# A change to a kernel

A Trainium2 kernel in raw Bass. Each change is traced through the code before it is run; then its result is given, and at the end why.

## The inputs

The reference program's inputs, by name, type and shape:

~~~text
x: float32 [4, 512, 512]
ctx_2048: float32 [4, 512, 512]
L0_ffn_attn_norm_w: float32 [512]
L0_ffn_q_w: float32 [2048, 512]
L0_ffn_k_w: float32 [512, 512]
L0_ffn_v_w: float32 [512, 512]
L0_ffn_o_w: float32 [512, 2048]
L0_ffn_q_norm_w: float32 [128]
L0_ffn_k_norm_w: float32 [128]
L0_ffn_ffn_norm_w: float32 [512]
L0_ffn_gate_w: float32 [8, 512]
L0_ffn_wg: float32 [8, 352, 512]
L0_ffn_wu: float32 [8, 352, 512]
L0_ffn_wd: float32 [8, 512, 352]
~~~

## The kernel

This version passes the check below. Parts that the changes do not touch are left out, as marked.

~~~python
import concourse.bass as bass
from concourse import mybir
from contextlib import ExitStack
F32 = mybir.dt.float32
F32R = mybir.dt.float32r
BF16 = mybir.dt.bfloat16
U32 = mybir.dt.uint32
I32 = mybir.dt.int32
ALU = mybir.AluOpType
ACT = mybir.ActivationFunctionType
AX = mybir.AxisListType
B, S, D = 4, 512, 512
P = 128
NT = B * S // P
TT = S // P
KC = D // P
HD = 128
HQ, HKV = 16, 4
G = HQ // HKV
E, I = 8, 352
# ... lines 21 to 29 left out
ROW = D + 3
RMS, W1, W2 = D, D + 1, D + 2
class Steps:
    def __init__(self, engine, sem, base=0):
        self.engine, self.sem, self.base, self.n = engine, sem, base, 0
    def done(self, ins):
        self.n += 1
        ins.then_inc(self.sem, 1)
    def wait(self):
        self.engine.wait_ge(self.sem, self.base + self.n)
    def chain(self, ins):
        self.done(ins)
        self.wait()
def rsqrt(nc, chain, out, x, t, u):
    chain(nc.vector.tensor_scalar(u.bitcast(U32), x.bitcast(U32), 1, None, ALU.logical_shift_right))
    chain(nc.vector.tensor_scalar(out.bitcast(I32), u.bitcast(I32), -1.0, RSQRT_MAGIC, ALU.mult, ALU.add))
# ... lines 46 to 49 left out
def build(nc, x, ctxT, w_attn, wqkvo, qn, kn, cos, sin, w_ffn, gate, wexp, ident_d, mask_d, dispf_d, disph_d, out):
    with ExitStack() as ctx:
        ident = ctx.enter_context(nc.sbuf_tensor("ident", [P, P], F32))
        logits = ctx.enter_context(nc.sbuf_tensor("logits", [P, NT, E], F32))
        wx_dram = nc.dram_tensor("wx_scratch", (E, 2, P, ECOLS), F32, kind="Internal").ap()
        row_dram = nc.dram_tensor("row_scratch", (B * S, ROW), F32, kind="Internal").ap()
        wcolf, extra = ctx.enter_context(nc.sbuf_tensor("wcolf", [P, KC], F32)), ctx.enter_context(nc.sbuf_tensor("extra", [P, NT, 3], F32))
        last_acc = ctx.enter_context(nc.sbuf_tensor("last_acc", [P, TT, D], F32))
# ... lines 58 to 61 left out
        ecum = ctx.enter_context(nc.sbuf_tensor("ecum", [P, E], I32))
        gu_in, dn_in = ([ctx.enter_context(nc.semaphore(f"{n}{i}")) for i in range(RING_WE)] for n in ("gu_in", "dn_in"))
        def load_expert(sp, e, down):
            for a in range(2):
                at = (e % RING_WE * 2 + a) * ECOLS
                if down:
                    sp.dma_start(we[:, at + KC * GU:at + ECOLS].bitcast(F32), wx_dram[e, a, :, KC * GU:ECOLS]).then_inc(dn_in[e % RING_WE], 16)
                else:
                    sp.dma_start(we[:, at:at + KC * GU].bitcast(F32), wx_dram[e, a, :, 0:KC * GU]).then_inc(gu_in[e % RING_WE], 16)
        idg, ids, eoff, eneed = (ctx.enter_context(nc.sbuf_tensor(n, [P, NTP], I32)) for n in ("idg", "ids", "eoff", "eneed"))
        first, second = (ctx.enter_context(nc.sbuf_tensor(n, [P, NTP], F32)) for n in ("first", "second"))
        xg = [ctx.enter_context(nc.sbuf_tensor(f"xg{i}", [P, ROW], F32)) for i in range(NG)]
        x_in = [ctx.enter_context(nc.semaphore(f"xg_in{i}")) for i in range(NG)]
        moe(nc, dispf_d, disph_d, load_expert, we, gu_in, dn_in, ident, logits, idg, ids, first, second, eoff, eneed, ecum, extra, xg, x_in, last_acc,
# ... lines 76 to 134 left out
ECOLS = KC * GU + IC * D
PIECES = [(k * GU + u * I, I, k) for k in range(KC) for u in range(2)] + [(KC * GU + n * IP, IP, None) for n in range(IC * D // IP)]
NPIECE = E * len(PIECES)
RING_E = 2
NIT = B * HKV
# ... lines 140 to 143 left out
RAW = ([("q", j, c) for j in range(3) for c in range(6)] + [("o", 0, c) for c in range(G)] + [("q", 3, c) for c in range(6)]
# ... lines 145 to 148 left out
def need(engine, sem, count):
    if count > 0:
        engine.wait_ge(sem, count)
def units(it, h, place):
    b, g = divmod(it, HKV)
    slot = (h, place)
    if b + 1 < B:
# ... lines 156 to 158 left out
    for kind, i in FILL.get(slot, ()):
        if (kind != "o" or it) and (it + 1 < NIT or kind in "ou"):
            yield kind, i
    if b + 1 < B:
# ... lines 163 to 173 left out
def mixer(nc, x, ctxT, w_attn, wqkvo, wexp, wx_dram, qn, kn, cos, sin, w_ffn, gate_d, ident_d, mask_d, ident, logits, wcolf, extra, last_acc,
          x2_saved, hid_added, row_dram, out):
    with ExitStack() as ctx:
        def sb(name, shape, dt=F32):
            return ctx.enter_context(nc.sbuf_tensor(name, shape, dt))
        def sem(name):
            return ctx.enter_context(nc.semaphore(name))
        NCH, QKV = 10, 6
        R = G * HD + HD
# ... lines 183 to 185 left out
        QS = [S - j * P for j in range(TT)]
        PT_AT = [sum(QS[:j]) for j in range(TT)]
        ws_dram = nc.dram_tensor("ws_scratch", (HKV, 2, P, NCH * CH), F32, kind="Internal").ap()
        identb, mask, mask_sb = sb("identb", [P, P], BF16), sb("mask", [P, P], BF16), sb("mask_sb", [P, P])
        tab = {(n, f): sb(f"tab_{n}_{f}", [P, TT, HD]) for n in "qk" for f in "cs"}
        wcol, gate = sb("wcol", [P, KC]), sb("gate", [P, KC, E])
        r2, hms = sb("r2", [P, NT]), sb("hms", [P, NT])
        acc = [last_acc] + [sb(f"acc{i}", [P, TT, D]) for i in range(1, RING_X)]
# ... lines 194 to 197 left out
        hT = [sb(f"hT_{n}", [P, KC, S], F32R) for n in ("hi", "lo")]
        rot = [sb(f"rot{i}", [P, R]) for i in range(2)]
        r = sb("r", [P, TT, R])
        qT = [sb(f"qT_{n}", [P, G, S], F32R) for n in ("hi", "lo")]
        kT = [[sb(f"kT{i}_{n}", [P, S], F32R) for n in ("hi", "lo")] for i in range(2)]
# ... lines 203 to 205 left out
        aT = [sb(f"aT_{n}", [P, RING_A, S], F32R) for n in ("hi", "lo")]
# ... lines 207 to 211 left out
        cb = sb("cb", [P, KC, S])
        camax, camaxall, cinv, cscale = (sb(n, [P, NB]) for n in ("camax", "camaxall", "cinv", "cscale"))
        xw = [sb(f"xw{i}", [P, D]) for i in range(2)]
        xm = sb("xm", [P, D])
# ... lines 216 to 218 left out
        first_rows = [xw[0][:, :], xw[1][:, :], prob[0][:, 0:D], prob[0][:, D:2 * D]]
# ... lines 220 to 230 left out
        bank = [ctx.enter_context(nc.psum_tensor(f"bank{i}", [P, S], F32)) for i in range(8)]
# ... lines 232 to 283 left out
        def _(sp):
            def load_x(f):
# ... lines 286 to 290 left out
                for t in range(TT):
                    sp.dma_start(acc[f % RING_X][:, t, :], x[f * S + t * P:f * S + (t + 1) * P, :]).then_inc(x_in[t], 16)
# ... lines 293 to 297 left out
            def load_raw(n):
                kind, j, c = RAW[n]
# ... lines 300 to 305 left out
                sp.dma_start(stage[n % RING_W], wqkvo[j, c if kind == "q" else QKV + c, :, :]).then_inc(stage_in[n % RING_W], 16)
            def load_exp(m):
# ... lines 308 to 312 left out
                e, (at, cols, _) = m // len(PIECES), PIECES[m % len(PIECES)]
                sp.dma_start(stage[n % RING_W][:, 0:cols], wexp[e, :, at:at + cols]).then_inc(stage_in[n % RING_W], 16)
            def save_exp(m):
                e, (at, cols, _) = m // len(PIECES), PIECES[m % len(PIECES)]
                sp.wait_ge(exp_hi, m + 1)
                sp.dma_start(wx_dram[e, 0, :, at:at + cols], ehi[m % RING_E][:, 0:cols].bitcast(F32)).then_inc(ehi_saved[m % RING_E], 16)
                sp.wait_ge(exp_lo, m + 1)
                sp.dma_start(wx_dram[e, 1, :, at:at + cols], stage[(NRAW + m) % RING_W][:, 0:cols]).then_inc(elo_saved[(NRAW + m) % RING_W], 16)
# ... lines 321 to 345 left out
            def save_x1(f):
                for t in range(TT):
                    sp.wait_ge(x1_ready, TT * f + t + 1)
                    sp.dma_start(out[f * S + t * P:f * S + (t + 1) * P, :], acc[f % RING_X][:, t, :]).then_inc(x1_saved, 16)
            def save_x2(rb):
                sp.wait_ge(o_added, TT * HKV * (rb + 1))
                sp.dma_start(row_dram[rb * S:(rb + 1) * S, 0:D].rearrange("(t p) d -> p t d", p=P), acc[rb % RING_X][:, :, :]).then_inc(x2_saved, 16)
# ... lines 353 to 366 left out
            for it in range(NIT):
# ... lines 368 to 370 left out
                if g == 0 and 1 <= b and b + 1 < B:
# ... lines 372 to 386 left out
                for h in range(G):
                    for place in range(1, 4):
                        for kind, m in units(it, h, place):
                            if kind == "ew":
# ... lines 391 to 393 left out
                        if (h, place) == (0, 3) and g == 2 and b + 1 < B:
                            save_x1(b + 1)
                            if b + 2 < B:
# ... lines 397 to 408 left out
            save_x2(B - 1)
            sp.wait_ge(x1_saved, 16 * TT * B)
# ... lines 411 to 415 left out
        def _(pool):
# ... lines 417 to 419 left out
            def add_hidden(b):
                pool.wait_ge(x1_saved, 16 * TT * (b + 1))
                pool.wait_ge(o_added, TT * HKV * (b + 1))
                pool.dma_start(out[b * S:(b + 1) * S, :].rearrange("(t p) d -> p t d", p=P), acc[b % RING_X][:, :, :], accum_op=ALU.add).then_inc(hid_added, 16)
# ... lines 424 to 445 left out
            def normalise(it, h, q):
                pool.wait_ge(inverted, 16 * it + 4 * h + q + 1)
                p = prob[(G * it + h) % (LAG + 1)][:, P_AT[q]:P_AT[q] + KEYS[q]]
                nc.gpsimd.tensor_tensor(p, p, rtotal[:, 4 * h + q:4 * h + q + 1].broadcast_to([P, KEYS[q]]), ALU.mult).then_inc(prob_ready, 1)
            def tables():
# ... lines 451 to 460 left out
                for n in "qk":
                    for a in range(2):
                        sl = slice(a * H, (a + 1) * H)
                        other = hrow[n][:, 0:H] if a else wneg[n]
                        nc.gpsimd.tensor_tensor(tab[n, "c"][:, :, sl], c3, hrow[n][:, sl].unsqueeze(1).broadcast_to([P, TT, H]), ALU.mult).then_inc(table_step, 1)
                        nc.gpsimd.tensor_tensor(tab[n, "s"][:, :, sl], s3, other.unsqueeze(1).broadcast_to([P, TT, H]), ALU.mult).then_inc(table_step, 1)
# ... lines 467 to 472 left out
            for it in range(NIT):
# ... lines 474 to 477 left out
                for h in range(G):
                    normalise(it, h, 0)
                    normalise(it, h, 1)
                    for kind, i in units(it, h, 1):
                        if kind in work:
                            work[kind](i)
                    normalise(it, h, 2)
                    for place in (2, 3):
                        for kind, i in units(it, h, place):
                            if kind in work:
                                work[kind](i)
        @block.tensor
        def _(pe):
# ... lines 491 to 539 left out
            def last_transposes(t):
# ... lines 541 to 544 left out
                for k in range(KC):
                    last = nc.tensor.transpose(bank[AUX + t][:, k * P:(k + 1) * P], acc[(B - 1) % RING_X][:, t, k * P:(k + 1) * P], ident[:, :])
                last.then_inc(rt_done, 1)
            def last_route(t):
# ... lines 549 to 551 left out
                for k in range(KC):
                    last = nc.tensor.matmul(bank[PV][:, t * E:(t + 1) * E], r[:, t, k * P:(k + 1) * P], gate[:, k, :], start=(k == 0), stop=(k == KC - 1))
                last.then_inc(rl_done, 1)
            def route(rb, t):
                pe.wait_ge(tok_ready, TT * rb + t + 1)
                pe.wait_ge(gate_ready, 1)
                for k in range(KC):
                    last = nc.tensor.matmul(bank[AUX][:, 0:E], xT[:, k, :], gate[:, k, :], start=(k == 0), stop=(k == KC - 1))
# ... lines 560 to 582 left out
            def transpose_qk(j, i):
# ... lines 584 to 589 left out
                if i == 2 and j:
                    b, g = divmod(it, HKV)
                    if g == 1 and b + 1 < B:
                        pe.wait_ge(x1_ready, TT * (b + 1) + 3)
                    if g == 2 and b + 1 < B:
# ... lines 595 to 599 left out
                at = G * HD if i == 0 else (i - 1) * HD
                for t in range(TT):
                    last = nc.tensor.transpose(bank[TR[i]][:, t * P:(t + 1) * P], r[:, t, at:at + HD], ident[:, :])
# ... lines 603 to 620 left out
            def values(s, j):
# ... lines 622 to 627 left out
                nc.tensor.matmul(bank[PV][:, j * P:S], v[it % (LAG + 1)][:, j, :], pT[:, PT_AT[j]:PT_AT[j] + QS[j]],
# ... lines 629 to 659 left out
            for it in range(NIT):
# ... lines 661 to 665 left out
                def fill(h, place):
                    for kind, i in units(it, h, place):
                        if kind in work:
                            work[kind](i)
# ... lines 670 to 710 left out
        def _(act):
# ... lines 712 to 726 left out
            def dequantise_rows(f, t):
                act.wait_ge(xr_ready, TT * f + t + 1)
                row, back = (xw[t % 2], ascale[t % 2]) if f else (first_rows[t], ascale_all[:, t, :])
                for k in range(KC):
                    sl = slice(k * P, (k + 1) * P)
                    last = nc.scalar.activation(row[:, sl], row[:, sl], ACT.Copy, scale=back[:, k:k + 1])
                last.then_inc(xd_ready, 1)
            def copy_xT(f, t):
# ... lines 735 to 739 left out
                nc.scalar.activation(xT[:, :, :].rearrange("p k n -> p (k n)") if f else r[:, t, 0:D], tr_bank(f, t)[:, :], ACT.Copy).then_inc(xT_ready, 1)
# ... lines 741 to 787 left out
            def square_rows(rb, t):
                act.wait_ge(o_added, TT * (HKV * (rb + 1) - 1) + t + 1)
                act.wait_ge(xt_done, TT * min(rb + 3, B))
# ... lines 791 to 794 left out
            def last_copy(t):
                act.wait_ge(rt_done, NT - TT + t + 1)
                act.wait_ge(qk_tr, (G + 1) * NIT)
                nc.scalar.activation(r[:, t, 0:D], bank[AUX + t][:, :], ACT.Copy).then_inc(tok_ready, 1)
# ... lines 799 to 842 left out
            for dst, src in ((ident[:, :], ident_d), (wcol[:, :], w_attn), (cos_sb, cos), (sin_sb, sin),
                             (hrow["q"], qn.rearrange("(a d) -> a d", a=1).broadcast_to([P, HD])),
                             (hrow["k"], kn.rearrange("(a d) -> a d", a=1).broadcast_to([P, HD]))):
# ... lines 846 to 881 left out
            for it in range(NIT):
# ... lines 883 to 890 left out
                def fill(h, place):
                    for kind, i in units(it, h, place):
                        if kind in work:
                            work[kind](i)
# ... lines 895 to 915 left out
            square_rows(B - 1, 0)
            last_copy(0)
            square_rows(B - 1, 1)
            last_copy(1)
            square_rows(B - 1, 2)
            square_rows(B - 1, 3)
# ... lines 922 to 924 left out
        def _(dve):
            own = Steps(dve, dve_own)
            def rows_stats(f, t):
                dve.wait_ge(x_in[t], 16 * (f + 1))
                own.done(nc.vector.bn_stats(stats[:, t, :], acc[f % RING_X][:, t, :]))
            def rows_norm(f):
                own.wait()
                for t in range(TT):
                    own.done(nc.vector.bn_aggr(mv[:, t, :], stats[:, t, :]))
                own.wait()
# ... lines 935 to 938 left out
            def row_scales(f, t):
# ... lines 940 to 945 left out
                own.done(nc.vector.tensor_scalar(ascale[t % 2][:, :], a, -1.0 / FP8_MAX, None, ALU.mult))
            def first_scales():
# ... lines 948 to 950 left out
                own.done(nc.vector.tensor_scalar(ascale_all[:, :, :], amax_all[:, :, :], -1.0 / FP8_MAX, None, ALU.mult))
            def first_row_maxima(t):
                dve.wait_ge(xhat_ready, t + 1)
                own.done(nc.vector.tensor_reduce(amax_all[:, t, :], first_rows[t].rearrange("p (k d) -> p k d", d=P), AX.X, ALU.max, apply_absolute_value=True))
# ... lines 955 to 958 left out
            def first_spread():
# ... lines 960 to 962 left out
                nc.vector.tensor_copy(cmb[:, :], cmx[:, :].broadcast_to([NB, P])).then_inc(cm_spread, 1)
# ... lines 964 to 996 left out
            def add_product(f, t):
# ... lines 998 to 1002 left out
                own.done(nc.vector.bn_stats(stats2[:, t, :], a))
            def sum_norm(f):
                own.wait()
                for t in range(TT):
                    own.done(nc.vector.bn_aggr(mv2[:, t, :], stats2[:, t, :]))
                own.wait()
# ... lines 1009 to 1015 left out
            def hidden_norm(f):
                rows = slice(f * TT, (f + 1) * TT)
                own.done(nc.vector.tensor_scalar(hms[:, rows], ms[:, :], 0.5e-6, None, ALU.mult))
                rsqrt(nc, own.chain, r2[:, rows], ms[:, :], t1[:, :], t2[:, :])
                dve.sem_inc(r2_ready, 1)
# ... lines 1021 to 1048 left out
            def route_norm(rb):
                dve.wait_ge(squared, TT * (rb + 1))
                rows = slice(rb * TT, (rb + 1) * TT)
                own.chain(nc.vector.tensor_scalar(rms_in[:, :], rms_in[:, :], 1.0 / D, 1e-6, ALU.mult, ALU.add))
                rsqrt(nc, own.chain, rms[:, rows], rms_in[:, :], t1[:, :], t2[:, :])
                dve.sem_inc(rms_ready, 1)
            def keep_logits(rb, t):
                n = TT * rb + t
                dve.wait_ge(rl_done, n + 1)
                nc.vector.tensor_scalar(logits[:, n, :], bank[AUX][:, 0:E], extra[:, n, 0:1], None, ALU.mult).then_inc(lg_ready, 1)
            def rotate(j, t, kv):
                n, at, heads, name = (kv_bank(j, t)[:, 0:HD], G * HD, 1, "k") if kv else (q_bank(j, t)[:, :], 0, G, "q")
# ... lines 1061 to 1073 left out
                o = r[:, t, at:at + heads * HD].rearrange("p (h d) -> p h d", h=heads)
                o2 = rot[t % 2][:, at:at + heads * HD].rearrange("p (h d) -> p h d", h=heads)
                c, s = tab[name, "c"][:, t, :], tab[name, "s"][:, t, :]
                nc.vector.tensor_tensor(o, src, c.unsqueeze(1).broadcast_to([P, heads, HD]), ALU.mult)
                nc.vector.tensor_tensor(o2[:, :, 0:H], src[:, :, H:HD], s[:, 0:H].unsqueeze(1).broadcast_to([P, heads, H]), ALU.mult)
                last = nc.vector.tensor_tensor(o2[:, :, H:HD], src[:, :, 0:H], s[:, H:HD].unsqueeze(1).broadcast_to([P, heads, H]), ALU.mult)
# ... lines 1080 to 1082 left out
            def start_norms(j):
                b = j // HKV
                flat, u = ssum[:, :, :].rearrange("p t h -> p (t h)"), n1[:, :]
                own.chain(nc.vector.scalar_tensor_tensor(ssum[:, :, :], ssum[:, :, :], 0.5 / HD,
                                                         hms[:, b * TT:(b + 1) * TT].unsqueeze(2).broadcast_to([P, TT, G + 1]), ALU.mult, ALU.add))
                own.chain(nc.vector.tensor_scalar(u.bitcast(U32), flat.bitcast(U32), 1, None, ALU.logical_shift_right))
                nc.vector.tensor_scalar(rn[:, :, :].rearrange("p t h -> p (t h)").bitcast(I32), u.bitcast(I32), -1.0,
                                        RSQRT_MAGIC - 2.0 ** 22, ALU.mult, ALU.add).then_inc(norm_seed, 1)
            def first_norms():
# ... lines 1092 to 1097 left out
                dve.sem_inc(norm_done, 1)
            def apply_norms(j):
# ... lines 1100 to 1102 left out
                nc.vector.tensor_tensor(k, k, rn[:, :, G:G + 1].broadcast_to([P, TT, HD]), ALU.mult).then_inc(k_ready, 1)
# ... lines 1104 to 1138 left out
            own.wait()
# ... lines 1140 to 1159 left out
            nc.vector.tensor_tensor(gate[:, :, :], gate[:, :, :], wcolf[:, :].unsqueeze(2).broadcast_to([P, KC, E]), ALU.mult).then_inc(gate_ready, 1)
# ... lines 1161 to 1173 left out
            for it in range(NIT):
# ... lines 1175 to 1177 left out
                        "n": lambda _: start_norms(it + 1), "m": lambda _: apply_norms(it + 1),
                        "xb": lambda t: rows_stats(b + 1, t), "xn": lambda _: rows_norm(b + 1), "xa": lambda t: row_scales(b + 1, t),
                        "xr": lambda t: round_rows(b + 1, t), "cm": lambda _: ctx_maxima(b + 1), "cs": lambda _: ctx_scales(b + 1),
                        "cr": lambda k: round_ctx(b + 1, k), "xp": lambda t: add_product(b + 1, t), "yn": lambda _: sum_norm(b + 1),
                        "yr": lambda _: hidden_norm(b + 1), "ht": lambda t: lo_h(b + 1, t),
                        "rn": lambda _: route_norm(b - 1), "rl": lambda t: keep_logits(b - 1, t),
                        "wq": lambda c: lo_qkv(it + 2, c), "wo": lambda c: lo_o(it - 1, c), "ew": lo_exp}
                def fill(h, place):
                    for kind, i in units(it, h, place):
                        if kind in work:
                            work[kind](i)
                for h in range(G):
                    s = G * it + h - LAG
                    maxima(it, h, 0)
                    maxima(it, h, 1)
                    invert(it, h, 0)
                    invert(it, h, 1)
                    maxima(it, h, 2)
                    fill(h, 1)
                    invert(it, h, 2)
                    maxima(it, h, 3)
                    fill(h, 2)
                    invert(it, h, 3)
                    if s >= 0:
                        lo_attn(s)
                    fill(h, 3)
            for s in range(G * NIT - LAG, G * NIT):
                lo_attn(s)
            for t in range(TT):
                add_output(NIT - 1, t)
            route_norm(B - 1)
            dve.wait_ge(rl_done, NT)
            nc.vector.tensor_tensor(logits[:, NT - TT:NT, :], bank[PV][:, 0:TT * E].rearrange("p (t e) -> p t e", e=E),
                                    rms[:, NT - TT:NT].unsqueeze(2).broadcast_to([P, TT, E]), ALU.mult).then_inc(lg_ready, TT)
            dve.wait_ge(lg_ready, NT)
NTILE = B * S * 2 // P + E - 1
NTP = 40
RING_WE = 4
# ... lines 1216 to 1222 stand in the diff
    with ExitStack() as ctx:
        def sb(name, shape, dt=F32):
            return ctx.enter_context(nc.sbuf_tensor(name, shape, dt))
        def sem(name):
            return ctx.enter_context(nc.semaphore(name))
        half, ws = [sb(f"half{i}", [P, 1]) for i in range(2)], [sb(f"ws{i}", [P, 1]) for i in range(2)]
        xT = [[sb(f"xT{i}_{n}", [P, KC, P], F32R) for i in range(2)] for n in ("hi", "lo")]
        sg = [sb(f"sg{i}", [P, I]) for i in range(2)]
        h = [sb(f"hh{i}", [P, IP]) for i in range(2)]
        hT = [[sb(f"hT2_{i}_{n}", [P, IC, P], F32R) for i in range(2)] for n in ("hi", "lo")]
        y = [sb(f"y{i}", [P, D]) for i in range(3)]
        xtr = ctx.enter_context(nc.psum_tensor("xtr", [P, D], F32))
# ... lines 1235 to 1241 stand in the diff
        half_ready, ws_ready = sem("half_ready"), sem("ws_ready")
        pos, tot, rps = gu[0][0][:, 0:E * NT], gu[0][1][:, 0:E], htr[:, 0:2 * NTP]
        JT = 2 * NT
        dispf, disph = sb("dispf", [P, DISPF_COLS]), sb("disph", [P, DISPH_COLS // 2])
        onesb = sb("onesb", [P, P], BF16)
        top, den = sb("rtop", [P, NT]), sb("den", [P, NT])
        best, key = [sb(f"best{c}", [P, NT]) for c in range(2)], sb("key", [P, NT])
        prob, rest, eq = sb("rprob", [P, NT, E]), sb("rest", [P, NT, E]), sb("eq", [P, NT, E])
        c1, c2 = sb("c1", [P, NT, E]), sb("c2", [P, NT, E])
        chT, incl, excl = sb("chT", [P, E * NT], BF16), sb("incl", [P, E * NT], BF16), sb("excl", [P, E * NT], BF16)
        nt, cum, base, one8 = sb("nt", [P, E]), sb("cum", [P, E]), sb("tbase", [P, E]), sb("one8", [P, E])
        slot = sb("slot", [P, E * NT])
        sl, hi = sb("sl", [P, JT]), sb("hi", [P, JT])
        hib, lob = sb("hib", [P, JT], BF16), sb("lob", [P, JT], BF16)
        spare = we[:, (RING_WE - 1) * 2 * ECOLS:RING_WE * 2 * ECOLS].bitcast(BF16)
        oh, iotas = (spare[:, i * P * JT:(i + 1) * P * JT].rearrange("p (q n) -> p q n", n=JT) for i in range(2))
        same = spare[:, 2 * P * JT:2 * P * JT + NTP * JT].rearrange("p (i n) -> p i n", n=JT)
        rhs = spare[:, 3 * P * JT:3 * P * JT + 2 * NTP * JT].rearrange("p (v i n) -> p v i n", i=NTP, n=JT)
        zrow = sb("zrow", [P, D])
# ... lines 1261 to 1274 stand in the diff
        def _(sp):
            def landed(e, down):
                sp.wait_ge((dn_in if down else gu_in)[e % RING_WE], 32 * (e // RING_WE + 1))
                sp.sem_inc(dn_ready if down else gu_ready, 1)
            sp.dma_start(dispf[:, :], dispf_d).then_inc(f_in, 16)
            sp.dma_start(disph[:, :], disph_d).then_inc(h_in, 16)
            sp.wait_ge(zeroed, 1)
            sp.dma_start(out[B * S:B * S + P, :], zrow[:, :]).then_inc(pad_saved, 16)
            load_expert(sp, 0, False)
            load_expert(sp, 0, True)
            sp.wait_ge(pad_saved, 16)
            sp.sem_inc(up_done, 1)
            sp.sem_inc(down_done, 1)
            landed(0, False)
            landed(0, True)
            for i in range(NG):
                sp.wait_ge(x_in[i], 16)
            for e in range(1, RING_WE):
                load_expert(sp, e, False)
                load_expert(sp, e, True)
            for e in range(1, RING_WE):
                landed(e, False)
                landed(e, True)
            for e in range(RING_WE, E):
                tiles = sp.value_load(ecum[0:1, e - RING_WE:e - RING_WE + 1], min_val=1, max_val=NTILE + 1)
                sp.wait_ge(up_done, tiles)
                load_expert(sp, e, False)
                landed(e, False)
                sp.wait_ge(down_done, tiles)
                load_expert(sp, e, True)
                landed(e, True)
        @block.gpsimd
        def _(pool):
            def gather(i):
                pool.wait_ge(xtr_done, i - NG + 1)
                pool.wait_ge(h_ready, i - NG + 1)
                pool.wait_ge(ws_ready, i - NG + 1)
                pool.indirect_dma_start(xg[i % NG][:, :], None, row_dram, bass.IndirectOffsetOnAxis(ap=idg[:, i:i + 1], axis=0)).then_inc(x_in[i % NG], 16)
            nc.gpsimd.memset(zrow[:, :], 0.0).then_inc(zeroed, 1)
            nc.gpsimd.memset(onesb[:, :], 1.0).then_inc(consts, 1)
            nc.gpsimd.memset(one8[:, :], 1.0).then_inc(consts, 1)
            pool.wait_ge(consts, 2)
            pool.wait_ge(extra_saved, 16)
            pool.wait_ge(x2_saved, 16 * B)
            pool.dma_start(out[(B - 1) * S:B * S, :].rearrange("(t p) d -> p t d", p=P), last_acc[:, :, :], accum_op=ALU.add).then_inc(hid_added, 16)
            pool.wait_ge(sources, 1)
            for i in range(NG):
                pool.indirect_dma_start(xg[i][:, :], None, row_dram, bass.IndirectOffsetOnAxis(ap=idg[:, i:i + 1], axis=0)).then_inc(x_in[i], 16)
# ... lines 1323 to 1335 stand in the diff
                pe.wait_ge(x_in[i % NG], 16 * (i // NG + 1))
                if i:
                    pe.wait_ge(xT_ready, i)
                for k in range(KC):
                    last = nc.tensor.transpose(xtr[:, k * P:(k + 1) * P], xg[i % NG][:, k * P:(k + 1) * P], ident[:, :])
                last.then_inc(xtr_done, 1)
            def up(i, at):
                pe.wait_ge(xT_ready, i + 1)
                if i >= 2:
                    pe.wait_ge(h_ready, i - 1)
                for u in range(2):
                    for k in range(KC):
                        for n, (a, c) in enumerate(SPLITS):
                            last = nc.tensor.matmul(gu[i % 2][u][:, 0:I], xT[a][i % 2][:, k, :], we[:, bass.ds(at + (c * ECOLS + k * GU + u * I), I)],
                                                    start=(k == 0 and n == 0), stop=(k == KC - 1 and n == 2))
                last.then_inc(up_done, 1)
            def transposes_h(i):
                pe.wait_ge(h_ready, i + 1)
                if i:
                    pe.wait_ge(hT_ready, i)
                for c in range(IC):
                    last = nc.tensor.transpose(htr[:, c * P:(c + 1) * P], h[i % 2][:, c * P:(c + 1) * P], ident[:, :])
                last.then_inc(htr_done, 1)
            def down(i, at):
                pe.wait_ge(hT_ready, i + 1)
                if i >= 2:
                    pe.wait_ge(y_ready, i - 1)
                for c in range(IC):
                    for n, (a, b) in enumerate(SPLITS):
# ... lines 1365 to 1370 stand in the diff
                return pe.value_load(eneed[0:1, i:i + 1], min_val=1, max_val=E)
            pe.wait_ge(consts, 2)
            pe.wait_ge(h_in, 16)
            pe.wait_ge(counted, 1)
            nc.tensor.matmul(tot, onesb[:, :], incl[:, :].rearrange("p (e t) -> p e t", t=NT)[:, :, NT - 1], start=True, stop=True)
            nc.tensor.matmul(pos, trib, chT[:, :], start=True, stop=False)
            nc.tensor.matmul(pos, onesb[:, :], excl[:, :], start=False, stop=True).then_inc(placed, 1)
            for n in range(JT):
                pe.wait_ge(onehots, 1 if n < NT else 2)
# ... lines 1380 to 1385 stand in the diff
                pe.wait_ge(gu_ready, expert(i))
# ... lines 1387 to 1405 stand in the diff
                act.wait_ge(xtr_done, i + 1)
                if i >= 2:
                    act.wait_ge(up_done, i)
                nc.scalar.activation(xT[0][i % 2][:, :, :], xtr[:, :].rearrange("p (k n) -> p k n", n=P), ACT.Copy).then_inc(xT_hi, 1)
            def hi_hidden(i):
                act.wait_ge(htr_done, i + 1)
                if i >= 2:
                    act.wait_ge(down_done, i)
                nc.scalar.activation(hT[0][i % 2][:, :, :], htr[:, 0:IP].rearrange("p (c n) -> p c n", n=P), ACT.Copy).then_inc(hT_hi, 1)
            act.wait_ge(shifted, 1)
            nc.scalar.activation(prob[:, :, :], prob[:, :, :], ACT.Exp).then_inc(exped, 1)
            act.wait_ge(h_in, 16)
            nc.scalar.activation(iotas[:, :, :], iotab.unsqueeze(2).broadcast_to([P, P, JT]), ACT.Copy).then_inc(spread, 1)
            act.wait_ge(weighed, 2)
            act.dma_start(row_dram[:, RMS:ROW].rearrange("(t p) d -> p t d", p=P), extra[:, :, :]).then_inc(extra_saved, 16)
            hi_x(0)
            for i in range(NTILE):
                act.wait_ge(up_done, i + 2)
                act.wait_ge(x_in[i % NG], 16 * (i // NG + 1))
                if i >= 2:
                    act.wait_ge(h_ready, i - 1)
                nc.scalar.activation(sg[i % 2][:, :], gu[i % 2][0][:, 0:I], ACT.Silu, scale=xg[i % NG][:, RMS:RMS + 1]).then_inc(silu_done, 1)
                if i + 1 < NTILE:
                    hi_x(i + 1)
                if i:
                    scale_y(i - 1)
                hi_hidden(i)
            scale_y(NTILE - 1)
        @block.vector
        def _(dve):
            own = Steps(dve, own_sem)
            row = [P, NT, E]
            V = nc.vector
            def wide(t):
                return t[:, :].unsqueeze(2).broadcast_to(row)
            def choose(values, c, chosen):
                own.chain(V.tensor_reduce(best[c][:, :], values, AX.X, ALU.max))
                own.chain(V.tensor_tensor(eq[:, :, :], values, wide(best[c]), ALU.is_equal))
# ... lines 1444 to 1475 left out
            V.tensor_tensor(excl[:, :], incl[:, :], chT[:, :], ALU.subtract).then_inc(counted, 1)
            own.chain(V.tensor_tensor(den[:, :], best[0][:, :], best[1][:, :], ALU.add))
            own.chain(V.tensor_scalar(den[:, :], den[:, :], 1e-9, None, ALU.add))
            own.chain(V.reciprocal(top[:, :], den[:, :]))
            for c in range(2):
                V.tensor_tensor(extra[:, :, 1 + c], best[c][:, :], top[:, :], ALU.mult).then_inc(weighed, 1)
            dve.wait_ge(placed, 1)
            dve.wait_ge(consts, 2)
            own.chain(V.tensor_scalar(nt[:, :], tot, 63.5, 1.0 / P, ALU.add, ALU.mult))
            own.chain(V.tensor_scalar(nt[:, :], nt[:, :], ROUND23, None, ALU.add))
            own.chain(V.tensor_scalar(nt[:, :], nt[:, :], ROUND23, None, ALU.subtract))
            own.chain(V.tensor_tensor_scan(cum[:, :], one8[:, :], nt[:, :], 0.0, ALU.mult, ALU.add))
            own.chain(V.tensor_tensor(base[:, :], cum[:, :], nt[:, :], ALU.subtract))
            own.chain(V.tensor_scalar(base[:, :], base[:, :], float(P), None, ALU.mult))
            own.chain(V.tensor_tensor(slot[:, :].rearrange("p (e t) -> p e t", t=NT), pos.rearrange("p (e t) -> p e t", t=NT),
                                      base[:, :].unsqueeze(2).broadcast_to([P, E, NT]), ALU.add))
            slots = slot[:, :].rearrange("p (e t) -> p t e", t=NT)
            own.done(V.tensor_tensor(c1[:, :, :], c1[:, :, :], slots, ALU.mult))
            own.chain(V.tensor_tensor(c2[:, :, :], c2[:, :, :], slots, ALU.mult))
            own.done(V.tensor_reduce(sl[:, 0:NT], c1[:, :, :], AX.X, ALU.add))
            own.chain(V.tensor_reduce(sl[:, NT:JT], c2[:, :, :], AX.X, ALU.add))
            own.chain(V.tensor_scalar(hi[:, :], sl[:, :], 63.5, 1.0 / P, ALU.subtract, ALU.mult))
            own.chain(V.tensor_scalar(hi[:, :], hi[:, :], ROUND23, None, ALU.add))
            own.chain(V.tensor_scalar(hi[:, :], hi[:, :], ROUND23, None, ALU.subtract))
            own.done(V.tensor_copy(hib[:, :], hi[:, :]))
            own.chain(V.scalar_tensor_tensor(lob[:, :], hi[:, :], -float(P), sl[:, :], ALU.mult, ALU.add))
            grid = [P, NTP, JT]
            dve.wait_ge(h_in, 16)
            own.chain(V.tensor_tensor(same[:, :, :], i40b.rearrange("p (i n) -> p i n", n=JT), hib[:, :].unsqueeze(1).broadcast_to(grid), ALU.is_equal))
            own.done(V.tensor_tensor(rhs[:, 0, :, :], same[:, :, :], code.unsqueeze(1).broadcast_to(grid), ALU.mult))
            own.chain(V.tensor_scalar(rhs[:, 1, :, :], same[:, :, :], pidx, None, ALU.mult))
            dve.wait_ge(spread, 1)
            for c in range(2):
                some = slice(c * NT, (c + 1) * NT)
                V.tensor_tensor(oh[:, :, some], iotas[:, :, some], lob[:, some].unsqueeze(1).broadcast_to([P, P, NT]), ALU.is_equal).then_inc(onehots, 1)
            own.chain(V.tensor_tensor(ge[:, :, :], tile_no.unsqueeze(2).broadcast_to([P, NTP, E]),
                                      cum[:, :].unsqueeze(1).broadcast_to([P, NTP, E]), ALU.is_ge))
# ... lines 1513 to 1518 stand in the diff
            own.done(V.tensor_scalar(ecum[:, :], cum[:, :], 1.0, None, ALU.add))
            dve.wait_ge(inverted, 1)
            own.chain(V.tensor_copy(res[:, :, :], rps.rearrange("p (v i) -> p v i", i=NTP)))
            own.done(V.tensor_scalar(second[:, :], res[:, 0, :], NT + 0.5, None, ALU.is_gt))
            own.done(V.tensor_scalar(first[:, :], res[:, 0, :], NT + 0.5, None, ALU.is_lt))
            own.chain(V.tensor_scalar(tmp[:, :], res[:, 0, :], 0.5, None, ALU.is_lt))
            own.chain(V.scalar_tensor_tensor(res[:, 0, :], second[:, :], -float(NT), res[:, 0, :], ALU.mult, ALU.add))
            own.chain(V.tensor_scalar(res[:, 0, :], res[:, 0, :], -1.0, 0.0, ALU.add, ALU.max))
            own.chain(V.scalar_tensor_tensor(res[:, 1, :], res[:, 0, :], float(P), res[:, 1, :], ALU.mult, ALU.add))
            V.tensor_copy(idg[:, :], res[:, 1, :]).then_inc(sources, 1)
            own.chain(V.scalar_tensor_tensor(ids[:, :], tmp[:, :], pad_row, res[:, 1, :], ALU.mult, ALU.add))
            dve.wait_ge(sources, 1)
            lo_x(0)
            for i in range(NTILE):
                dve.wait_ge(silu_done, i + 1)
                if i >= 2:
                    dve.wait_ge(htr_done, i - 1)
                nc.vector.scalar_tensor_tensor(h[i % 2][:, 0:I], gu[i % 2][1][:, 0:I], xg[i % NG][:, RMS:RMS + 1], sg[i % 2][:, :],
                                               ALU.mult, ALU.mult).then_inc(h_ready, 1)
                if i + 1 < NTILE:
                    lo_x(i + 1)
                dve.wait_ge(hT_hi, i + 1)
                if i >= 2:
                    dve.wait_ge(down_done, i)
                nc.vector.tensor_tensor(hT[1][i % 2][:, :, :], htr[:, 0:IP].rearrange("p (c n) -> p c n", n=P), hT[0][i % 2][:, :, :].bitcast(F32),
                                        ALU.subtract).then_inc(hT_ready, 1)
                slot_weight(i)
def kernel(x, ctx_2048, L0_ffn_attn_norm_w, L0_ffn_q_w, L0_ffn_k_w, L0_ffn_v_w, L0_ffn_o_w, L0_ffn_q_norm_w, L0_ffn_k_norm_w,
           L0_ffn_ffn_norm_w, L0_ffn_gate_w, L0_ffn_wg, L0_ffn_wu, L0_ffn_wd):
    import numpy as np
    import concourse.bacc as bacc
    from concourse.bass_utils import run_bass_kernel_spmd
    f = np.float32
    qT = np.asarray(L0_ffn_q_w).reshape(HKV, G * HD, D).transpose(0, 2, 1)
    kT = np.asarray(L0_ffn_k_w).reshape(HKV, HD, D).transpose(0, 2, 1)
    vT = np.asarray(L0_ffn_v_w).reshape(HKV, HD, D).transpose(0, 2, 1)
    oT = np.asarray(L0_ffn_o_w).T.reshape(HKV, G, HD, D)
    wqkvo = np.zeros((HKV, 10, P, 512), f)
    wqkvo[:, 0:4] = qT.reshape(HKV, KC, P, 512)
    kv = np.concatenate([kT, vT], axis=2).reshape(HKV, 2, 2, P, 2 * HD)
    wqkvo[:, 4:6] = kv.transpose(0, 1, 3, 2, 4).reshape(HKV, 2, P, 512)
    wqkvo[:, 6:10] = oT
    wexp = np.zeros((E, P, ECOLS), f)
    gu = np.concatenate([np.asarray(L0_ffn_wg), np.asarray(L0_ffn_wu)], axis=1).transpose(0, 2, 1).reshape(E, KC, P, GU)
    wexp[:, :, :KC * GU] = gu.transpose(0, 2, 1, 3).reshape(E, P, KC * GU)
    padded = np.zeros((E, IP, D), f)
    padded[:, :I] = np.asarray(L0_ffn_wd).transpose(0, 2, 1)
    wexp[:, :, KC * GU:] = padded.reshape(E, IC, P, D).transpose(0, 2, 1, 3).reshape(E, P, IC * D)
    gate = np.asarray(L0_ffn_gate_w).T.reshape(KC, P, E).transpose(1, 0, 2)
    p, jt = np.arange(P, dtype=f), np.arange(2 * NT)
    reset = np.ones((E, NT), f)
    reset[:, 0] = 0
# ... lines 1571 to 1577 stand in the diff
    disph = np.ascontiguousarray((disph.view(np.uint32) >> 16).astype(np.uint16)).view(f)
    freqs = (f(1.0) / np.power(f(1000000.0), np.arange(0, HD, 2, dtype=f) / f(HD), dtype=f)).astype(f)
    angle = np.outer(np.arange(S, dtype=f), freqs).astype(f)
    tables = [t.astype(f).reshape(TT, P, HD // 2).transpose(1, 0, 2).reshape(P, TT * HD // 2) for t in (np.cos(angle), np.sin(angle))]
    mask = np.where(np.arange(P)[None, :] > np.arange(P)[:, None], f(-1e30), f(0.0)).astype(f)
    arrays = {
        "x": np.asarray(x).reshape(B * S, D), "ctxT": np.asarray(ctx_2048).transpose(0, 2, 1), "w_attn": np.asarray(L0_ffn_attn_norm_w).reshape(KC, P).T,
        "wqkvo": wqkvo, "qn": np.asarray(L0_ffn_q_norm_w), "kn": np.asarray(L0_ffn_k_norm_w), "cos": tables[0], "sin": tables[1],
        "w_ffn": np.asarray(L0_ffn_ffn_norm_w).reshape(KC, P).T, "gate": gate, "wexp": wexp, "ident": np.eye(P, dtype=f), "mask": mask, "dispf": dispf, "disph": disph,
    }
    arrays = {f"in_{n}": np.ascontiguousarray(a) for n, a in arrays.items()}
    nc = bacc.Bacc("TRN2", target_bir_lowering=False, num_devices=1)
    args = [nc.dram_tensor(n, a.shape, mybir.dt.from_np(a.dtype), kind="ExternalInput").ap() for n, a in arrays.items()]
    out = nc.dram_tensor("out", (B * S + P, D), F32, kind="ExternalOutput").ap()
    build(nc, *args, out)
    r = run_bass_kernel_spmd(nc, [arrays], core_ids=[0])
    return r.results[0]["out"][:B * S].reshape(B, S, D)
~~~

## The check

Each version is built for the chip and then run in the instruction-level simulator with its race detector on. The run must end, and the outputs must be finite and agree with the reference within bounds. A version can fail by a data race, a semaphore race, a deadlock, NaN or inf, wrong values, a read of memory that it has not written, or a refusal by the build. The simulator fills memory that was never written with NaN and refuses most reads of bytes that still belong to an earlier tile.

## Change 1, to the kernel above

~~~diff
--- before.py
+++ after.py
@@ -1216,7 +1216,7 @@
 ROUND23 = 1.5 * 2.0 ** 23
 NG = 4
 EARLY = 2
-DISPF_COLS = 2 * E * NT + 2 + NTP
+DISPF_COLS = 2 * E * NT + 2 + 3 * NTP
 DISPH_COLS = 2 * P + 2 * NT + NTP * 2 * NT
 def moe(nc, dispf_d, disph_d, load_expert, we, gu_in, dn_in, ident, logits, idg, ids, first, second, eoff, eneed, ecum, extra, xg, x_in, last_acc,
         x2_saved, hid_added, row_dram, out):
@@ -1235,7 +1235,7 @@
         gu = [[ctx.enter_context(nc.psum_tensor(f"gu{i}_{u}", [P, D], F32)) for u in range(2)] for i in range(2)]
         htr = ctx.enter_context(nc.psum_tensor("htr", [P, D], F32))
         dn = [ctx.enter_context(nc.psum_tensor(f"dn{i}", [P, D], F32)) for i in range(2)]
-        y_out = sem("y_out")
+        y_out = [sem(f"y_out{i}") for i in range(3)]
         gu_ready, dn_ready, xT_hi, hT_hi = sem("gu_ready"), sem("dn_ready"), sem("exT_hi"), sem("ehT_hi")
         xtr_done, xT_ready, up_done, silu_done, h_ready = (sem(n) for n in ("xtr_done", "xT_ready", "eup_done", "esilu_done", "h_ready"))
         htr_done, hT_ready, down_done, y_ready, padded = (sem(n) for n in ("htr_done", "hT_ready", "edown_done", "y_ready", "padded"))
@@ -1261,14 +1261,16 @@
         res = sb("res", [P, 2, NTP])
         tmp, wrap = sb("tmp40", [P, NTP]), sb("wrap40", [P, NTP])
         ge = sb("ge", [P, NTP, E])
+        starts, owed = sb("starts", [P, 2, NTP]), sb("owed", [P, 2, NTP], I32)
         zeroed, pad_saved, extra_saved = sem("zeroed"), sem("pad_saved"), sem("extra_saved")
         f_in, h_in, own_sem, shifted, exped = sem("dispf_in"), sem("disph_in"), sem("down_own"), sem("shifted"), sem("exped")
-        spread, sources = sem("spread"), sem("sources")
+        spread, sources, owed_ready, out_free = sem("spread"), sem("sources"), sem("owed_ready"), sem("out_free")
         consts, counted, placed, weighed, onehots, inverted = (sem(n) for n in ("dconsts", "counted", "placed", "weighed", "onehots", "dinverted"))
         block = ctx.enter_context(nc.Block())
         at = 2 * E * NT
         reset_f, order = dispf[:, 0:E * NT], dispf[:, E * NT:at].rearrange("p (t e) -> p t e", e=E)
         pidx, pad_row, tile_no = dispf[:, at:at + 1], dispf[:, at + 1:at + 2], dispf[:, at + 2:at + 2 + NTP]
+        landed_by = dispf[:, at + 2 + NTP:at + 2 + 3 * NTP].rearrange("p (d i) -> p d i", i=NTP)
         table = disph[:, :].bitcast(BF16)
         trib, iotab, code, i40b = table[:, 0:P], table[:, P:2 * P], table[:, 2 * P:2 * P + JT], table[:, 2 * P + JT:2 * P + JT + NTP * JT]
         @block.sync
@@ -1323,13 +1325,13 @@
             pool.wait_ge(hid_added, 16 * B)
             for i in range(NTILE):
                 pool.wait_ge(y_ready, i + 1)
-                if i:
-                    pool.wait_ge(y_out, 16 * i)
+                pool.wait_ge(out_free, i + 1)
                 pool.indirect_dma_start(out, bass.IndirectOffsetOnAxis(ap=ids[:, i:i + 1], axis=0), y[i % 3][:, :], None,
-                                        compute_op=ALU.add).then_inc(y_out, 16)
+                                        compute_op=ALU.add).then_inc(y_out[i % 3], 16)
                 if i + NG < NTILE:
                     gather(i + NG)
-            pool.wait_ge(y_out, 16 * NTILE)
+            for k in range(3):
+                pool.wait_ge(y_out[k], 16 * len(range(k, NTILE, 3)))
         @block.tensor
         def _(pe):
             def transposes(i):
@@ -1365,6 +1367,12 @@
                         last = nc.tensor.matmul(dn[i % 2][:, :], hT[a][i % 2][:, c, :], we[:, bass.ds(at + (b * ECOLS + KC * GU + c * D), D)],
                                                 start=(c == 0 and n == 0), stop=(c == IC - 1 and n == 2))
                 last.then_inc(down_done, 1)
+            def other_rows(i):
+                back = range(1, min(i, 2) + 1)
+                counts = [pe.value_load(owed[0:1, d - 1, i:i + 1], min_val=1, max_val=16 * NTILE) for d in back]
+                for d, count in zip(back, counts):
+                    pe.wait_ge(y_out[(i - d) % 3], count)
+                pe.sem_inc(out_free, 1)
             def offset(i):
                 return pe.value_load(eoff[0:1, i:i + 1], min_val=0, max_val=(RING_WE - 1) * 2 * ECOLS)
             def expert(i):
@@ -1380,6 +1388,7 @@
                 last = nc.tensor.matmul(rps, oh[:, :, n], rhs[:, :, :, n], start=(n == 0), stop=(n == JT - 1))
             last.then_inc(inverted, 1)
             transposes(0)
+            pe.wait_ge(owed_ready, 1)
             now, before = offset(0), None
             for i in range(NTILE):
                 ahead = offset(i + 1) if i + 1 < NTILE else None
@@ -1387,19 +1396,23 @@
                 up(i, now)
                 if i + 1 < NTILE:
                     transposes(i + 1)
+                if i >= 2:
+                    other_rows(i - 2)
                 if i:
                     pe.wait_ge(dn_ready, expert(i - 1))
                     down(i - 1, before)
                 transposes_h(i)
                 before, now = now, ahead
+            other_rows(NTILE - 2)
             pe.wait_ge(dn_ready, expert(NTILE - 1))
             down(NTILE - 1, before)
+            other_rows(NTILE - 1)
         @block.scalar
         def _(act):
             def scale_y(i):
                 act.wait_ge(down_done, i + 2)
                 if i >= 3:
-                    act.wait_ge(y_out, 16 * (i - 2))
+                    act.wait_ge(y_out[i % 3], 16 * (i // 3))
                 act.wait_ge(ws_ready, i + 1)
                 nc.scalar.activation(y[i % 3][:, :], dn[i % 2][:, :], ACT.Copy, scale=ws[i % 2][:, :]).then_inc(y_ready, 1)
             def hi_x(i):
@@ -1513,6 +1526,11 @@
             own.chain(V.tensor_reduce(tmp[:, :], ge[:, :, :], AX.X, ALU.add))
             own.done(V.tensor_scalar(eneed[:, :], tmp[:, :], float(E - 1), 1.0, ALU.min, ALU.add))
             own.chain(V.tensor_scalar(tmp[:, :], tmp[:, :], float(E - 1), None, ALU.min))
+            for d in range(2):
+                own.done(V.tensor_tensor(starts[:, d, 1:NTP], tmp[:, 1:NTP], tmp[:, 0:NTP - 1], ALU.not_equal))
+            own.wait()
+            own.chain(V.tensor_tensor(starts[:, :, 1:NTP], starts[:, :, 1:NTP], landed_by[:, :, 1:NTP], ALU.mult))
+            V.tensor_scalar(owed[:, :, 1:NTP], starts[:, :, 1:NTP], 1.0, None, ALU.max).then_inc(owed_ready, 1)
             own.chain(V.tensor_scalar(wrap[:, :], tmp[:, :], RING_WE - 0.5, -float(RING_WE), ALU.is_gt, ALU.mult))
             own.chain(V.tensor_tensor(tmp[:, :], tmp[:, :], wrap[:, :], ALU.add))
             own.chain(V.tensor_scalar(eoff[:, :], tmp[:, :], float(2 * ECOLS), None, ALU.mult))
@@ -1571,7 +1589,7 @@
     every = np.ones((P, 1), f)
     dispf = np.concatenate([
         every * reset.reshape(1, -1), every * np.tile(E - np.arange(E, dtype=f), NT)[None, :], p[:, None], B * S + p[:, None],
-        every * np.arange(NTP, dtype=f)[None, :]], axis=1).astype(f)
+        every * np.arange(NTP, dtype=f)[None, :], every * np.concatenate([16 * ((np.arange(NTP) - d) // 3 + 1) for d in (1, 2)])[None, :]], axis=1).astype(f)
     disph = np.concatenate([
         (p[:, None] < p[None, :]).astype(f), every * p[None, :], every * (jt % NT + 1 + NT * (jt // NT)).astype(f)[None, :],
         every * np.repeat(np.arange(NTP, dtype=f), 2 * NT)[None, :]], axis=1).astype(f)
~~~

### Trace

1. The hunks in order.
   - `DISPF_COLS` grows by 2*NTP = 80 columns.
   - `y_out` becomes three semaphores.
   - `starts` (F32 [P,2,40]), `owed` (I32 [P,2,40]), `owed_ready`, `out_free` and the view `landed_by` are new.
   - Pool's scatter waits on `out_free` in place of the previous scatter's `y_out`, increments `y_out[i % 3]`, and ends with three waits.
   - PE gains `other_rows`, a wait on `owed_ready` and three call sites.
   - `scale_y` waits on `y_out[i % 3]`.
   - DVE computes `owed`, and the host fills 80 more columns.

2. Host columns. The row is 128 + 128 + 1 + 1 + 40 + 80 with E*NT = 8*16 = 128, so 378. `DISPF_COLS` = 256 + 2 + 120 = 378. `landed_by` starts at `at + 2 + NTP` = 298 and ends at 378, d-major, as the host concatenates it. The two new allocations and the 80 new columns add 320 bytes per partition each, 960 in all, and a total cannot be formed.

3. Are the counts right? Scatter j increments `y_out[j % 3]` and is increment number j//3 + 1 there. For tile i and distance d, `16 * ((i - d) // 3 + 1)` is the full count for scatter i-d. At i=1, d=1 it is 16; at i=20 the pair is 16*7 = 112 on sem 1 and 16*7 = 112 on sem 0; at i=38 it is 208 on sem 1 and 208 on sem 0. The bound 16*39 = 624 holds them.

4. Who writes `owed` before PE loads it? DVE writes columns 1 to 39 of both planes, then increments `owed_ready`; PE runs `pe.wait_ge(owed_ready, 1)` before the loop. `other_rows(0)` has `back` empty, and i=1 reads only d=1, so column 0 is never read. On DVE, `tmp` is complete because its clamp is chained; the two not_equal writes are followed by `own.wait()`, and the product is chained. The reads of `tmp` finish before `tmp` changes. All operands are SBUF and start on partition 0, so the Vector quadrant hazard in the Trainium skill does not arise.

5. Can it deadlock? PE trip i calls `other_rows(i - 2)`, which can wait for scatters i-3 and i-4. Scatter i-3 needs `out_free` i-2, given in trip i-1, and `y_ready` i-2. That needs `down(i-3)`, which PE issued in trip i-2, and ACT's earlier work there. At i=5 the wait concerns scatters 2 and 1: `down(2)` was in trip 3 and `other_rows(2)` in trip 4. The gather Pool places between scatters 1 and 2 is gather(5), whose waits concern tile 1. Afterwards `other_rows(37)` waits on scatters 36 and 35, and `other_rows(38)` on 37 and 36; `down(37)` ran in trip 38 and `down(38)` precedes the last call. No wait points forward.

6. Does the ring of y tiles hold? `scale_y(i)` waits `y_out[i % 3]` at 16*(i//3). For i=3 that is 16, scatter 0 landed; for i=38 it is 16*12 = 192, scatters 2, 5, ..., 35. Scatter i needs `y_ready` i+1, so scatter i-3 has fully landed first. One scatter per semaphore is in flight at a time, which meets the skill's DMA rule that in-flight transfers should not share one, and a full wait cannot mix increments. Pool's last waits are 208 on each.

7. What order remains between scatter i and scatters i-1, i-2? With `starts` 1 the wait is the full count. With `starts` 0 the product is 0, and `max` with 1.0 makes it 1. A count of 1 proves nothing about the last scatter: for i=37, d=1 it is `y_out[0] >= 1`, already met by scatter 0, while scatter 36 may be in flight. So the wait for 1 by itself does not order two tiles of equal expert number. The skill's DMA page says that accumulating DMAs over the same bytes must wait for the earlier semaphore, since either addition may be lost, and that one engine or queue gives no order.

8. Do tiles of one real expert share rows? The slots of an expert hold distinct tokens, one choice per token, as `pos` counts them. Full tiles have no empty slots; only the last tile of an expert has them. So real tiles of one expert name disjoint rows. A one-tile expert: tiles i (new), i+1 (new), i+2 (same as i+1). Tile i+2 waits only at 1, but scatter i+1 was held until scatter i landed, and Pool issues in order. That case closes.

9. What of empty slots? `tmp` is 1 where `res[:, 0, :]` is under 0.5, and `ids` then becomes `pad_row`, B*S + p. Every empty slot on partition p names the same row 2048 + p. Between different experts the full wait orders these. What about tiles past the last used one? NTILE = 32 + 7 = 39, while the used tiles number the sum of the rounded-up counts, between 32 and 39. For a tile past the end, `ge` is 1 for all eight experts, giving 8, and the clamp `float(E - 1), None, ALU.min` makes it 7. Expert 7's tiles also give 7, so not_equal yields 0 for every tail tile.

10. A middle example: 36 used tiles. Tiles 36, 37 and 38 are wholly empty, so each of their scatters accumulates onto all 128 rows 2048 to 2175; tile 35, expert 7's last, touches some of them. `other_rows(37)` loads 1 and 1: `y_out[0] >= 1` (scatter 36's semaphore) was met by scatter 0 and `y_out[2] >= 1` by scatter 2. Pool then issues scatter 37 after `y_ready` 38, which depends on `down(37)` and on scatter 34, not on scatter 36. `gather` no longer runs there (37 + 4 > 38). Scatters 36 and 37 therefore read, add and write the same DRAM rows with nothing between them. Before the change, `pool.wait_ge(y_out, 16 * i)` was that order.

11. Would it corrupt the result? The rows past B*S are cut off by `[:B * S]`, so the returned values are untouched and the failure would be the race itself. It needs at least two tail tiles, or one tail tile with expert 7's last tile part empty; ordinary routing gives this nearly always, though the inputs are not printed. A detector that took the whole of `out` as the footprint would also object to tiles of one expert after the last gather. Timing may hide it: a tile's work may outlast a scatter, and how the detector credits the early wait at 1 is not shown.

12. Weighing. Counts, initialisation, the y ring and progress all close. The fault left is the unordered accumulate of the all-empty tail tiles onto the shared pad rows. The forecast is a data race in DRAM, with a pass possible if the detector does not see overlap between these scatters.

Verdict before the run: it fails with a data race (chance of passing: 33 in 100).

### Result

The version failed with a data race.

~~~text
RaceCondition: Single-core race (core 0)
READ(out) without proper synchronization with prior op WRITE(out) that updates y_out2 to 192, but this READ only waited on y_out2 >= 176. Both are SDMA packets (numbered per (queue, engine) ring, over the whole run, in the order their producers registered them): prior is packet #78 on SWDGE queue 0 (qPoolDynamic) engine 0; current is packet #79 on SWDGE queue 0 (qPoolDynamic) engine 0: same ring (engine 0), but no packet from #78 up to (not including) #79 carries DMB, and a bit on the later packet itself orders nothing before it. Remedy: DMB on the earlier packet (or one between them) if the p [cut]
Prior Instruction I-16074 :  PL DMACopy out=[dt.float32@out_set:[[512, 2176], [1, 512]]] in=[dt.float32@y2_set:[[512, 128], [1, 512]], dt.int32@ids_set+35:[[40, 128], [1, 1]], R[Pool_last_index_16072]] queue=qPoolDynamic mode=Copy oob_is_err=True cce_op=AluOpType.add single_packet=False ant_dge_precooked=False  update:S[y_out2]+=16
Current Instruction I-16079 :  PL DMACopy out=[dt.float32@out_set:[[512, 2176], [1, 512]]] in=[dt.float32@y0_set:[[512, 128], [1, 512]], dt.int32@ids_set+36:[[40, 128], [1, 1]], R[Pool_last_index_16077]] queue=qPoolDynamic mode=Copy oob_is_err=True cce_op=AluOpType.add single_packet=False ant_dge_precooked=False  update:S[y_out0]+=16
~~~

## Trying a fix

Steps 9 and 10 found this. The prior DMA uses `ids` column 35 and takes `y_out2` to 192; the current one, column 36, reads `out` knowing only 176. A repair must set `starts` for every tail tile, so it must compare before `tmp` is clamped.

~~~diff
--- before.py
+++ after.py
@@ -1526,8 +1526,8 @@
             own.chain(V.tensor_reduce(tmp[:, :], ge[:, :, :], AX.X, ALU.add))
             own.done(V.tensor_scalar(eneed[:, :], tmp[:, :], float(E - 1), 1.0, ALU.min, ALU.add))
+            for d in range(2):
+                own.done(V.scalar_tensor_tensor(starts[:, d, 1:NTP], tmp[:, 0:NTP - 1], float(E - 1), tmp[:, 1:NTP], ALU.min, ALU.not_equal))
+            own.wait()
             own.chain(V.tensor_scalar(tmp[:, :], tmp[:, :], float(E - 1), None, ALU.min))
-            for d in range(2):
-                own.done(V.tensor_tensor(starts[:, d, 1:NTP], tmp[:, 1:NTP], tmp[:, 0:NTP - 1], ALU.not_equal))
-            own.wait()
             own.chain(V.tensor_tensor(starts[:, :, 1:NTP], starts[:, :, 1:NTP], landed_by[:, :, 1:NTP], ALU.mult))
             V.tensor_scalar(owed[:, :, 1:NTP], starts[:, :, 1:NTP], 1.0, None, ALU.max).then_inc(owed_ready, 1)
~~~

Each tail tile has sum 8, while its predecessor, limited to 7, differs, so `owed` holds both full counts. Real tiles compare as before, and the clamp still precedes `wrap`. Scatter i-3 stays ordered through the y ring, and progress was traced with full waits. No space or count changes. The risks are a refusal of `not_equal` as second operation, or a later race between real tiles that the first error hid; both look small. Chance of passing: 86 in 100.

The patched version passed the check.

The run confirms that testing tail tiles before the clamp closes the race for the check; the patched version was not run on a chip. It cures the fault, giving up here the overlap of tail scatters with the scatters just before them. Real tiles keep the relaxed order. That real tiles of one expert name different rows rests partly on lines 1444 to 1475, which are left out; the pass agrees with it. "it must compare before `tmp` is clamped" is too strong: a separate test for tail tiles, or separate pad rows, could also serve.

## Why change 1 failed

The rule, from the Trainium skill's DMA page, is that an accumulating DMA must wait for the earlier one's semaphore when both touch the same bytes. Within one ring a read is not ordered after an earlier write, and across engines nothing is ordered. Before the change `pool.wait_ge(y_out, 16 * i)` supplied that wait. A chip may lose pad-row additions, but `[:B * S]` discards those rows, so the result is unharmed.

On a chip. Only the checker objects to this; by the code and the pages no harm to the result on a chip follows (not run).

The trace in hindsight. The forecast was right. Steps 7, 9 and 10 decided it: the wait for 1, the clamp, and the shared pad rows. Step 10 worked the pair 36 and 37; the message names 35 and 36. The patch changes `owed` for tail tiles alone and the error went away, so 36 is a tail tile, and then 37 and 38 are too, which step 11 covers with "at least two tail tiles".

Step 9 is too wide: "not_equal yields 0 for every tail tile". An expert with no tokens gets no tile, since 63.5/128 rounds to 0; with expert 7 empty, the first tail tile has `starts` 1.

The doubt in step 11 about a detector taking "the whole of `out`" is not settled by this pass. The doubt whether timing or the wait for 1 hides the race is settled: neither did. The routing itself is not printed.

To carry over. When a full wait between accumulating scatters is relaxed to a test on group number, check that padding slots and unused tail tiles, which a clamp can merge into the last group, either do not share destination rows or keep the full wait between the scatters that do.
